# Throttling the GpSimd queue's indirect gathers and scatters with periodic waits on their landing semaphores

A Trainium2 kernel in raw Bass, reviewed for correctness before it was run.

## The reference

~~~python
import numpy as np
import jax
import jax.numpy as jnp
def _softmax(x, axis=-1):
    return jax.nn.softmax(x, axis=axis)
def _gelu(x):
    return jax.nn.gelu(x, approximate=True)
def _silu(x):
    return jax.nn.silu(x)
def _sigmoid(x):
    return jax.nn.sigmoid(x)
def _layernorm(x, axis=-1, eps=1e-05):
    m = jnp.mean(x, axis=axis, keepdims=True)
    v = jnp.var(x, axis=axis, keepdims=True)
    return (x - m) / jnp.sqrt(v + eps)
def _scatter_add(tgt, idx, src, axis=0):
    return tgt.at[idx].add(src)
def _segment_sum(src, seg, n):
    return jax.ops.segment_sum(src, seg, n)
kernel_name = 'mk_gnn_resnorm_d1_gnn_r64_b99fca'
def setup_inputs(seed: int=0):
    np.random.seed(seed)
    _w = jnp.asarray
    def _rec_inputs():
        import jax
        import jax.numpy as jnp
        _gk = jax.random.key(seed)
        x = -0.000202 + 1 * jax.random.normal(jax.random.fold_in(_gk, 1), (100000, 128), jnp.float32)
        src = jax.random.randint(jax.random.fold_in(_gk, 2), (25000,), 0, 100000, jnp.int32)
        dst = jnp.minimum((100000 * jax.random.uniform(jax.random.fold_in(_gk, 3), (25000,)) ** 2.0).astype(jnp.int32), 99999)
        _o = jnp.argsort(dst, stable=True)
        src = src[_o]
        dst = dst[_o]
        edge_attr_128 = -5.16925e-05 + 1.00005 * jax.random.normal(jax.random.fold_in(_gk, 11), (25000, 128), jnp.float32)
        edge_weight1 = jax.random.uniform(jax.random.fold_in(_gk, 13), (25000, 1), jnp.float32, 0.0, 0.999999)
        return (x, src, dst, edge_attr_128, edge_weight1)
    x, src, dst, edge_attr_128, edge_weight1 = _rec_inputs()
    def _L0_gnn_setup():
        import jax, jax.numpy as jnp
        import numpy as np
        N_NODES = 50000
        N_EDGES = 12500
        IN_CH = 128
        OUT_CH = 128
        EDGE_DIM = 128
        key = jax.random.key(seed)
        ks = jax.random.split(key, 10)
        x = jax.random.normal(ks[0], (N_NODES, IN_CH), dtype=jnp.float32)
        edge_index = jax.random.randint(ks[1], (2, N_EDGES), 0, N_NODES, dtype=jnp.int64)
        edge_attr = jax.random.normal(ks[2], (N_EDGES, EDGE_DIM), dtype=jnp.float32)
        conf = jax.random.uniform(ks[3], (N_EDGES, 1), dtype=jnp.float32)
        d_in = IN_CH * 2 + EDGE_DIM
        s1 = 1.0 / np.sqrt(d_in)
        s2 = 1.0 / np.sqrt(OUT_CH)
        s3 = 1.0 / np.sqrt(OUT_CH + 1)
        W1 = jax.random.uniform(ks[4], (d_in, OUT_CH), jnp.float32, -s1, s1)
        b1 = jax.random.uniform(ks[5], (OUT_CH,), jnp.float32, -s1, s1)
        W2 = jax.random.uniform(ks[6], (OUT_CH, OUT_CH), jnp.float32, -s2, s2)
        b2 = jax.random.uniform(ks[7], (OUT_CH,), jnp.float32, -s2, s2)
        Wa = jax.random.uniform(ks[8], (OUT_CH + 1, 1), jnp.float32, -s3, s3)
        ba = jax.random.uniform(ks[9], (1,), jnp.float32, -s3, s3)
        return {'x': x, 'edge_index': edge_index, 'edge_attr': edge_attr, 'calibrated_vlm_conf': conf, 'W1': W1, 'b1': b1, 'W2': W2, 'b2': b2, 'Wa': Wa, 'ba': ba}
    _L0_gnn_all = _L0_gnn_setup()
    _L0_gnn_in = {k: v for k, v in _L0_gnn_all.items() if k in ('W1', 'b1', 'W2', 'b2', 'Wa', 'ba')}
    del _L0_gnn_all
    return {'x': x, 'src': src, 'dst': dst, 'edge_attr_128': edge_attr_128, 'edge_weight1': edge_weight1, 'L0_gnn_W1': _L0_gnn_in['W1'], 'L0_gnn_b1': _L0_gnn_in['b1'], 'L0_gnn_W2': _L0_gnn_in['W2'], 'L0_gnn_b2': _L0_gnn_in['b2'], 'L0_gnn_Wa': _L0_gnn_in['Wa'], 'L0_gnn_ba': _L0_gnn_in['ba']}
def reference(x, src, dst, edge_attr_128, edge_weight1, L0_gnn_W1, L0_gnn_b1, L0_gnn_W2, L0_gnn_b2, L0_gnn_Wa, L0_gnn_ba):
    import jax
    import jax.numpy as jnp
    def _L0_gnn_ref(x, edge_index, edge_attr, calibrated_vlm_conf, W1, b1, W2, b2, Wa, ba):
        import jax, jax.numpy as jnp
        import numpy as np
        N_NODES = 50000
        N_EDGES = 12500
        IN_CH = 128
        OUT_CH = 128
        EDGE_DIM = 128
        row, col = (edge_index[0], edge_index[1])
        src, tgt = (x[row], x[col])
        msg_input = jnp.concatenate([src, tgt, edge_attr], axis=-1)
        h = jax.nn.relu(msg_input @ W1 + b1)
        msg = h @ W2 + b2
        attn_input = jnp.concatenate([msg, calibrated_vlm_conf], axis=-1)
        attn_weight = jax.nn.sigmoid(attn_input @ Wa + ba)
        gated_msg = msg * attn_weight
        out = jax.ops.segment_sum(gated_msg, col, num_segments=x.shape[0])
        return out
    edge_index = jnp.stack([src, dst])
    x = _layernorm(x + _L0_gnn_ref(x, edge_index, edge_attr_128, edge_weight1, L0_gnn_W1, L0_gnn_b1, L0_gnn_W2, L0_gnn_b2, L0_gnn_Wa, L0_gnn_ba), axis=-1)
    return x
_drawn_inputs = setup_inputs
def setup_inputs(seed=0):
    import zlib
    import numpy as np
    out = dict(_drawn_inputs(seed))
    spreads = {}
    factors = {'edge_weight1': 8.0, 'L0_gnn_b1': 8.0, 'L0_gnn_b2': 3.398, 'L0_gnn_Wa': 8.0}
    for name, (base, spread) in spreads.items():
        noise = np.random.default_rng([zlib.crc32(name.encode()), seed]).standard_normal(out[name].shape)
        drawn = base * np.exp(spread * noise) if base else spread * noise
        out[name] = jnp.asarray(drawn.astype(out[name].dtype))
    for name, factor in factors.items():
        out[name] = (out[name] * factor).astype(out[name].dtype)
    return out
~~~

## The kernel before

This version passed the check below.

Parts that the change does not touch are left out, as marked.

~~~python
from contextlib import ExitStack
import concourse.bass as bass
from concourse import mybir
from concourse.alu_op_type import AluOpType as ALU
ACT = mybir.ActivationFunctionType
F32 = mybir.dt.float32
I32 = mybir.dt.int32
AX_X = mybir.AxisListType.X
P = 128
EPS = 1e-5
FAR = 1 << 20
G = 4
RING = 4
SLOTS = 6
TRIO = 3
ROWS = 11
STATS = 6
DT = 64
DG = DT // G
LISTS = 3
LT = 44
LG = LT // G
E0 = DT * P
LIST_E = LT * P
HEAD_T = 8
NB = 91
ND = NB * P
CHUNK = ROWS * P
KG = (1, 1, 1, 1, 2, 2, 2, 2, 2, 2, 3, 3, 3, 3, 3, 4)
KA = (1, 2, 2, 2, 2, 3, 3, 3, 3, 3, 4, 4, 4, 4, 4, 4)
LOW = 48
FINAL = {15: 91, 14: 91, 13: 70, 12: 70, 11: 70, 10: 70, 9: 37, 8: 37, 7: 37, 6: 37,
         5: 14, 4: 14, 3: 14, 2: 4, 1: 4, 0: 4}
V_LOW = 77
LIST_CHUNKS = (15, 39, 63)
S_, D_ = "list", "near"
STEPS = (
    [(S_, 0), (S_, 1), (D_, 15), (S_, 2), (S_, 3), (D_, 14)] + [(S_, i) for i in range(4, 11)]
    + [(S_, 11), (S_, 12), (D_, 13), (S_, 13), (S_, 14), (D_, 12), (S_, 15), (S_, 16), (D_, 11),
       (S_, 17), (S_, 18), (D_, 10), (S_, 19), (S_, 20), (D_, 9), (S_, 21), (D_, 8)]
    + [(S_, 22), (S_, 23), (D_, 7), (S_, 24), (S_, 25), (D_, 6), (S_, 26), (S_, 27), (D_, 5),
       (S_, 28), (S_, 29), (D_, 4), (S_, 30), (S_, 31), (D_, 3), (S_, 32), (D_, 2)]
    + [(D_, 1), (D_, 0)])
K = len(STEPS)
STEP_OF = {at: k for k, at in enumerate(STEPS)}
SCATTERS = {15: (0, 1), 18: (2, 3), 21: (4, 5), 24: (6, 7), 27: (8, 9), 29: (10,),
            32: (11, 12), 35: (13, 14), 38: (15, 16), 41: (17, 18), 44: (19, 20), 46: (21,),
            48: tuple(range(22, 33))}
STASH_G = 14
NEAR_OUT = {4: (77, 91), 5: (70, 77), 13: (59, 70), 14: (48, 59), 15: (37, 48), 19: (26, 37),
            20: (14, 26), 23: (4, 14), 25: (0, 4)}
NEAR_BATCHES = tuple(sorted(NEAR_OUT))
BATCHES = 26
HEAD_STEP = {l: STEP_OF[(S_, LG * (l + 1) - 1)] + 1 for l in range(LISTS)}
TAIL_STEP = {l: STEP_OF[(S_, LG * l)] + 1 for l in range(1, LISTS)}
V_STEP = 7
ACT_ROWS = (7, 7, 8)
NEAR_ACT = 6
BESIDE = 8
SSTEPS = 13
RSQRT_BITS = 0x5F3759DF
def near_number(g):
    return DG - 1 - g
def step_near(n):
    return STEP_OF[(D_, DG - 1 - n)]
def is_list(k):
    return 0 <= k < K and STEPS[k][0] == S_
def is_near(k):
    return 0 <= k < K and STEPS[k][0] == D_
def half_of(n, widths):
    return 8 * (n % 2) if widths[DG - 1 - n] <= 2 else 0
def before_in_buffer(n, widths):
    alone = n == 0 or widths[DG - 1 - n] > 2 or widths[DG - n] > 2
    return n if alone else n - 1
def sum_uses():
    uses = []
    for k in range(K + 1):
        if is_near(k - 1):
            uses += [(D_, near_number(STEPS[k - 1][1]), j) for j in range(G)]
        if k == V_STEP:
            uses.append(("v",))
        for l in range(LISTS):
            if k == TAIL_STEP.get(l):
                uses.append(("tail", l))
            if k == HEAD_STEP[l]:
                uses.append(("head", l))
    return {u: i for i, u in enumerate(uses)}
USE = sum_uses()
USES = list(USE)
EXTRAS = [u for u in USES if u[0] != D_]
def list_groups_of(b):
    return [STEPS[k - 1][1] for k in (2 * b - 1, 2 * b) if is_list(k - 1)]
def columns(b):
    at, n = {}, 0
    if 3 * b < 63:
        at["nodes"] = n
        n += TRIO * ROWS
    for i in list_groups_of(b):
        at[i] = n
        n += G
    if b in NEAR_OUT:
        at["near"] = n
        n += NEAR_OUT[b][1] - NEAR_OUT[b][0]
    return at, n
COLS = [columns(b)[0] for b in range(BATCHES)]
WIDTH = [columns(b)[1] for b in range(BATCHES)]
WIDEST = max(WIDTH)
NEAR_IN = {0: (76, 91), 1: (62, 76), 2: (48, 62), 6: (32, 48), 8: (16, 32), 10: (0, 16)}
NEAR_PIECES = 3
ADDED_BEFORE = {4: 2, 5: 2, 13: 6, 14: 6, 15: 6, 19: 10, 20: 10, 23: 13, 25: 16}
def stats_of(b):
    return (TRIO if "nodes" in COLS[b] else 0) + len(list_groups_of(b)) + (b in NEAR_OUT)
STATS_BEFORE = [sum(stats_of(b) for b in range(n)) for n in range(BATCHES + 1)]
def build(nc, x, src, dstw, attr, conf, W1, b1, W2, b2, Wa, ba, out):
    N, F = x.shape
    T = src.shape[1]
    assert src.shape[0] == P and F == P and T == DT + LISTS * LT
    CHUNKS = -(-(N - ND) // CHUNK)
    assert CHUNKS == 63
    REST_P = (N - ND - (CHUNKS - 1) * CHUNK) // ROWS
    assert (CHUNKS - 1) * CHUNK + REST_P * ROWS == N - ND
    ROOT = float(F) ** 0.5
    with ExitStack() as ctx:
        def sb(name, shape, dt=F32):
            return ctx.enter_context(nc.sbuf_tensor(name, shape, dt))
        def psum(name, shape):
            return ctx.enter_context(nc.psum_tensor(name, shape, F32))
        def sem(name):
            return ctx.enter_context(nc.semaphore(name))
        def sems(name, n):
            return [sem(f"{name}{i}") for i in range(n)]
        ident = sb("ident", [P, P])
        upper = sb("upper", [P, P])
        shift = sb("shift", [P, P])
        corner = sb("corner", [P, P])
        ones_all = sb("ones_all", [P, P])
        w1 = sb("w1", [P, 3, F])
        b1_col = sb("b1_col", [P, 1])
        w2x = sb("w2x", [P, F + 1])
        b2_all = sb("b2_all", [P, F + 1])
        b2_col = sb("b2_col", [P, 1])
        wa_col = sb("wa_col", [P, 1])
        wa_conf = sb("wa_conf", [P, 1])
        ba_all = sb("ba_all", [P, 1])
        lin_const = sb("lin_const", [P, 1])
        src_list = sb("src_list", [P, LISTS, LT], I32)
        dst_list = sb("dst_list", [P, LISTS, LT], I32)
        src_near = sb("src_near", [P, DT], I32)
        row_idx = sb("row_idx", [P, LISTS, LT], I32)
        keep = sb("keep", [P, LISTS, LT])
        is_head = sb("is_head", [P, LISTS, LT])
        lin = sb("lin", [P, T])
        node_of = sb("node_of", [P, DT, 4])
        in_block = sb("in_block", [P, DT])
        v_match = sb("v_match", [1, P])
        base_row = sb("base_row", [1, DT], I32)
        block_row = sb("block_row", [1, DT + 1], I32)
        unsorted = sb("unsorted", [1, 1], I32)
        iota = sb("iota", [P, 4 * P])
        rows_src = sb("rows_src", [P, RING, G, F])
        rows_dst = sb("rows_dst", [P, RING, G, F])
        attr_in = sb("attr_in", [P, RING, G, F])
        near_dst = sb("near_dst", [P, 2, G * P], I32)
        near_x = sb("near_x", [P, 16, F])
# ... lines 165 to 174 left out
        tail = sb("tail", [P, 2, F])
        stash = sb("stash", [P, STASH_G * G, F])
        near = sb("near", [P, NB, F])
        nodes = sb("nodes", [P, SLOTS, ROWS, F])
# ... lines 179 to 185 left out
        LW = LISTS * (LT + 2)
        dst_win = at(0, LW, I32).rearrange("p (l w) -> p l w", l=LISTS)
        dst_f = at(256, LW).rearrange("p (l w) -> p l w", l=LISTS)
        skip = at(512, LISTS * LT).rearrange("p (l t) -> p l t", l=LISTS)
        long_head = at(768, LISTS * (LT - HEAD_T))
        long_sum = at(900, 4)
        dst_all = at(1024, T + 2, I32)
# ... lines 193 to 195 left out
        near_rows_f = at(2304, 2 * P)
        conf_list = at(2816, LISTS * LT).rearrange("p (l t) -> p l t", l=LISTS)
        w2_turned = at(3072, P)
        firsts = at(3328, DT + 1, I32)
# ... lines 200 to 237 left out
        line = nc.dram_tensor("line", (P * T + 2,), I32, kind="Internal").ap()
        sums_by_node = nc.dram_tensor("sums_by_node", (N, F), F32, kind="Internal").ap()
# ... lines 240 to 272 left out
        lin_ready = sem("lin_ready")
        src_got = sems("src_got", RING)
        dst_got = sems("dst_got", RING)
        attr_landed = sems("attr_landed", RING)
        near_dst_landed = sems("near_dst_landed", 2)
        near_x_landed = sems("near_x_landed", 2)
# ... lines 279 to 307 left out
        out_ready = sem("out_ready")
        scattered = sems("scattered", STASH_G)
        extra_taken = sem("extra_taken")
        head_step = sem("head_step")
# ... lines 312 to 337 left out
        block = ctx.enter_context(nc.Block())
        def wait(eng, semaphore, value):
            if value > 0:
                eng.wait_ge(semaphore, value)
        def chunk_parts(c):
            return REST_P if c == CHUNKS - 1 else P
# ... lines 344 to 351 left out
        def runs(flat, first, width):
            return bass.AP(flat.tensor, first, [[LT, P], [LIST_E, LISTS], [1, width]])
        def list_slot(i):
            return (i % STASH_G) * G
        def table(t, i):
            return t[:, i // LG, (i % LG) * G:(i % LG) * G + G]
        def column(t, i, j):
            return t[:, i // LG, (i % LG) * G + j:(i % LG) * G + j + 1]
        def attr_of(k):
            kind, i = STEPS[k]
            if kind == D_:
                return attr[i * G * P:(i + 1) * G * P].rearrange("(j p) f -> p j f", p=P)
            first = E0 + (i // LG) * LIST_E
            runs_of = attr[first:first + LIST_E].rearrange("(p t) f -> p t f", p=P)
            return runs_of[:, (i % LG) * G:(i % LG) * G + G]
        @block.sync
        def _(sp):
            src_flat = src.rearrange("p t -> (p t)")
            conf_flat = conf.rearrange("p t -> (p t)")
            sp.dma_start(src_list[:], runs(src, E0, LT)).then_inc(src_in, 16)
            sp.dma_start(line[0:P * T].rearrange("(p t) -> p t", p=P), dstw[:, 0:T]).then_inc(line_in, 16)
            sp.dma_start(line[P * T:P * T + 2].rearrange("(u t) -> u t", u=1), dstw[P - 1:P, T:T + 2]
                         ).then_inc(line_in, 16)
            def load_nodes(c):
                n = chunk_parts(c)
                sp.dma_start(nodes[0:n, c % SLOTS], chunk_of(x, c)).then_inc(x_landed[c % SLOTS], 16)
            def load_attr(k):
                sp.dma_start(attr_in[:, k % RING], attr_of(k)).then_inc(attr_landed[k % RING], 16)
            sp.dma_start(near_rows[0:DT, P:2 * P].bitcast(I32), src_flat[0:E0].rearrange("(t e) -> t e", e=P)
                         ).then_inc(near_in, 16)
            sp.dma_start(near_rows[0:DT, 2 * P:3 * P], conf_flat[0:E0].rearrange("(t e) -> t e", e=P)
                         ).then_inc(near_in, 16)
            load_attr(0)
            load_nodes(0)
            sp.wait_ge(line_in, 32)
            sp.dma_start(dst_win, runs(line, E0, LT + 2)).then_inc(dst_in, 16)
            sp.dma_start(near_rows[0:DT, 0:P].bitcast(I32), line[1:1 + E0].rearrange("(t e) -> t e", e=P)
                         ).then_inc(near_in, 16)
            sp.dma_start(firsts[0:1, :], bass.AP(line.tensor, 1, [[0, 1], [P, DT + 1]]),
                         allow_slow_non_contiguous=True).then_inc(picks_in, 16)
            sp.dma_start(finals[0:1, :], bass.AP(line.tensor, P, [[0, 1], [P, 152]]),
                         allow_slow_non_contiguous=True).then_inc(picks_in, 16)
            consts = [
                (w1[:], W1.rearrange("(c k) o -> k c o", c=3)),
                (b1_col[:], b1.rearrange("(o u) -> o u", u=1)),
                (w2x[:, 0:F], W2),
                (b2_all[:, 0:F], b2.rearrange("(u o) -> u o", u=1).partition_broadcast(P)),
                (b2_col[:], b2.rearrange("(o u) -> o u", u=1)),
                (wa_col[:], Wa[0:F, :]),
                (wa_conf[:], Wa[F:F + 1, :].partition_broadcast(P)),
                (ba_all[:], ba.rearrange("(u o) -> u o", u=1).partition_broadcast(P)),
            ]
            for dst, source in consts:
                sp.dma_start(dst, source).then_inc(consts_in, 16)
            sp.dma_start(conf_list, runs(conf, E0, LT)).then_inc(conf_in, 16)
            sp.dma_start(dst_all, dstw).then_inc(all_in, 16)
            def load_near_dst(n):
                g = DG - 1 - n
                wait(sp, pick_ready, n - 1)
                sp.dma_start(near_dst[:, n % 2, :], bass.AP(line.tensor, 1 + g * G * P, [[0, P], [1, G * P]])
                             ).then_inc(near_dst_landed[n % 2], 16)
            def load_near_x(n):
                g = DG - 1 - n
                at_ = half_of(n, KG)
                done = before_in_buffer(n, KG)
                if done:
                    sp.wait_ge(turned_ps_ready, 3 * step_near(done - 1) + 2)
                sp.wait_ge(near_tables, 1)
                for j in range(G):
                    base = sp.value_load(base_row[0:1, g * G + j:g * G + j + 1], min_val=0, max_val=N - 4 * P)
                    sp.dma_start(near_x[:, at_ + j * KG[g]:at_ + (j + 1) * KG[g], :],
                                 x[bass.ds(base, P * KG[g]), :].rearrange("(p k) f -> p k f", k=KG[g])
                                 ).then_inc(near_x_landed[n % 2], 16)
            def store_nodes(c):
                u, nth = c % SLOTS, c // SLOTS + 1
                n = chunk_parts(c)
                sp.wait_ge(act_normed[u], nth)
                sp.wait_ge(dve_normed[u], nth)
                sp.dma_start(chunk_of(out, c), nodes[0:n, u]).then_inc(stored[u], 16)
            def reload_nodes(c):
                wait(sp, stored[c % SLOTS], 16 * (c // SLOTS))
                load_nodes(c)
            def store_near(b):
                q = NEAR_BATCHES.index(b)
                low, high = NEAR_OUT[b]
                sp.wait_ge(near_act_normed, q + 1)
                sp.wait_ge(near_dve_normed, q + 1)
                sp.dma_start(blocks_of(out, low, high), near[:, low:high, :]).then_inc(near_stored[q], 16)
            load_near_dst(0)
            load_near_dst(1)
            for c in (1, 2):
                load_nodes(c)
            for k in range(1, RING):
                load_attr(k)
            load_near_x(0)
            def load_near(k):
                if k not in NEAR_IN:
                    return
                low, high = NEAR_IN[k]
                sp.dma_start(near[:, low:high, :], blocks_of(x, low, high)).then_inc(near_landed[low < LOW], 16)
            for k in range(K + 2):
                if k + RING < K:
                    sp.wait_ge(turned_ps_ready, 3 * (k + 1))
                    load_attr(k + RING)
                if is_near(k + 3) and near_number(STEPS[k + 3][1]) > 1:
                    load_near_dst(near_number(STEPS[k + 3][1]))
                if is_near(k + 2) and k > 0:
                    load_near_x(near_number(STEPS[k + 2][1]))
                if k % 2 == 0:
                    for i in (0, 1):
                        if chunk_of_batch(k // 2 + 1, i) is not None:
                            reload_nodes(chunk_of_batch(k // 2 + 1, i))
                    load_near(k)
                    if chunk_of_batch(k // 2 - 1, 2) is not None:
                        store_nodes(chunk_of_batch(k // 2 - 1, 2))
                    if k // 2 - 1 in NEAR_OUT:
                        store_near(k // 2 - 1)
                else:
                    if chunk_of_batch((k + 1) // 2, 2) is not None:
                        reload_nodes(chunk_of_batch((k + 1) // 2, 2))
                    load_near(k)
                    for i in (0, 1):
                        if chunk_of_batch((k - 1) // 2, i) is not None:
                            store_nodes(chunk_of_batch((k - 1) // 2, i))
            store_near(BATCHES - 1)
            def general(sp):
                sp.wait_ge(any_start, 1)
                sp.dma_start(g_src, src).then_inc(any_tables, 16)
                sp.dma_start(g_dst, dstw).then_inc(any_tables, 16)
                sp.dma_start(g_lin, conf).then_inc(any_tables, 16)
                sp.wait_ge(any_zeroed, 1)
                zeros = nodes[:, 0]
                for c in range(CHUNKS):
                    sp.dma_start(chunk_of(sums_by_node, c), zeros[0:chunk_parts(c)]).then_inc(any_cleared, 16)
                sp.dma_start(blocks_of(sums_by_node, 0, NB), near[:]).then_inc(any_cleared, 16)
                attr_cols = attr.rearrange("(p t) f -> p t f", p=P)
                with sp.Fori(1, T + 1) as nth:
                    sp.wait_ge(any_start, nth)
                    sp.dma_start(attr_in[:, 0, 0, :], attr_cols[:, bass.ds(nth - 1, 1), :].rearrange("p u f -> p (u f)")
                                 ).then_inc(any_attr, 16)
            sp.wait_ge(flag_ready, 1)
            with sp.If(sp.value_load(unsorted[0:1, 0:1], min_val=0, max_val=1) > 0):
                general(sp)
            sp.nop()
        @block.gpsimd
        def _(pool):
            pool.memset(ident[:], 0.0).then_inc(pool_const, 1)
            pool.memset(shift[:], 0.0).then_inc(pool_const, 1)
            pool.memset(corner[:], 0.0).then_inc(pool_const, 1)
            pool.memset(upper[:], 1.0).then_inc(pool_const, 1)
            pool.memset(ones_all[:], 1.0).then_inc(pool_const, 1)
            pool.wait_ge(pool_const, 5)
            pool.affine_select(out=ident[:], in_=ident[:], compare_op=ALU.not_equal, fill=1.0, base=0,
                               pattern=[[-1, P]], channel_multiplier=1).then_inc(pool_const, 1)
            pool.affine_select(out=upper[:], in_=upper[:], compare_op=ALU.is_gt, fill=0.0, base=0,
                               pattern=[[1, P]], channel_multiplier=-1).then_inc(pool_const, 1)
            pool.affine_select(out=shift[:], in_=shift[:], compare_op=ALU.not_equal, fill=1.0, base=-1,
                               pattern=[[-1, P]], channel_multiplier=1).then_inc(pool_const, 1)
            pool.affine_select(out=corner[:], in_=corner[:], compare_op=ALU.not_equal, fill=1.0, base=1 - P,
                               pattern=[[-1, P]], channel_multiplier=1).then_inc(pool_const, 1)
            def gather_src(k):
                kind, i = STEPS[k]
                if k >= RING:
                    pool.wait_ge(turned_ps_ready, 3 * (k - RING) + 1)
                idx = table(src_list, i) if kind == S_ else src_near[:, i * G:(i + 1) * G]
                for j in range(G):
                    pool.indirect_dma_start(
                        out=rows_src[:, k % RING, j, :], out_offset=None, in_=x[:, :],
                        in_offset=bass.IndirectOffsetOnAxis(ap=idx[:, j:j + 1], axis=0),
                    ).then_inc(src_got[k % RING], 16)
            def gather_dst(i):
                if i >= RING:
                    pool.wait_ge(stashed, i - RING + 1)
                for j in range(G):
                    pool.indirect_dma_start(
                        out=rows_dst[:, i % RING, j, :], out_offset=None, in_=x[:, :],
                        in_offset=bass.IndirectOffsetOnAxis(ap=column(dst_list, i, j), axis=0),
                    ).then_inc(dst_got[i % RING], 16)
            def scatter(i):
                pool.wait_ge(out_ready, i + 1)
                for j in range(G):
                    pool.indirect_dma_start(
                        out=out[:, :], out_offset=bass.IndirectOffsetOnAxis(ap=column(row_idx, i, j), axis=0),
                        in_=stash[:, list_slot(i) + j, :], in_offset=None, bounds_check=last_node, oob_is_err=False,
                    ).then_inc(scattered[i % STASH_G], 16)
            last_node = pool.to_reg(N - 1)
            pool.wait_ge(src_in, 16)
            gather_src(0)
            gather_src(1)
            pool.wait_ge(dst_idx_ready, 1)
            gather_dst(0)
            gather_dst(1)
            for k in range(2, K):
                if k == 2:
                    pool.wait_ge(near_idx_ready, 1)
                gather_src(k)
                if is_list(k):
                    gather_dst(STEPS[k][1])
                for i in SCATTERS.get(k, ()):
                    if i in (0, 11, 22):
                        for u in range(SLOTS):
                            pool.wait_ge(stored[u], 16 * len(range(u, LIST_CHUNKS[i // LG], SLOTS)))
                    if i == 0:
                        pool.wait_ge(list_ready, 2)
                        pool.wait_ge(near_stored[0], 16)
                    scatter(i)
            for g in range(STASH_G):
                pool.wait_ge(scattered[g], 16 * G * len(range(g, LISTS * LG, STASH_G)))
            for q in range(len(NEAR_BATCHES)):
                pool.wait_ge(near_stored[q], 16)
            def get(to, source, idx, semaphore):
                pool.indirect_dma_start(
                    out=to, out_offset=None, in_=source[:, :],
                    in_offset=bass.IndirectOffsetOnAxis(ap=idx, axis=0)).then_inc(semaphore, 16)
            def put(to, idx, rows_, semaphore):
                pool.indirect_dma_start(
                    out=to[:, :], out_offset=bass.IndirectOffsetOnAxis(ap=idx, axis=0),
                    in_=rows_, in_offset=None, bounds_check=N - 1, oob_is_err=False).then_inc(semaphore, 16)
            def general():
                pool.sem_inc(any_start, 1)
                pool.wait_ge(any_cleared, 16 * (CHUNKS + 1))
                with pool.Fori(1, T + 1) as nth:
                    pool.wait_ge(pool_const, 9)
                    pool.wait_ge(any_idx_ready, nth)
                    get(rows_src[:, 0, 0, :], x, any_src[:, 0:1], any_got)
                    get(rows_dst[:, 0, 0, :], x, any_get[:, 0:1], any_got)
                    get(g_sum, sums_by_node, any_get[:, 0:1], any_got)
                    pool.wait_ge(pool_const, 9)
                    pool.wait_ge(any_new, nth)
                    put(sums_by_node, any_put[:, 0:1], g_new, any_put_done)
                    pool.wait_ge(any_put_done, nth * 16)
                    pool.sem_inc(any_start, 1)
                with pool.Fori(1, T + 1) as nth:
                    pool.wait_ge(pool_const, 9)
                    pool.wait_ge(all_idx_ready, nth)
                    get(g_sum, sums_by_node, any_get[:, 0:1], all_got)
                    get(g_x, x, any_get[:, 0:1], all_got)
                    pool.wait_ge(pool_const, 9)
                    pool.wait_ge(all_ready, nth)
                    put(out, any_put[:, 0:1], g_out, all_written)
                pool.wait_ge(all_written, 16 * T)
            pool.wait_ge(flag_ready, 1)
            with pool.If(pool.value_load(unsorted[0:1, 0:1], min_val=0, max_val=1) > 0):
                general()
            pool.nop()
        @block.scalar
        def _(act):
            def turn(k):
                for c in range(3):
                    act.wait_ge(turned_ps_ready, 3 * k + c + 1)
                    act.activation(turned[:, k % 2, c], turn_ps[:, c], ACT.Copy).then_inc(turned_ready, 1)
            def relu(k):
                act.wait_ge(hid_ps_ready, k + 1)
                act.activation(hid[:, k % 2], hid_ps[:], ACT.Relu, bias=b1_col[:, 0:1]).then_inc(hid_ready, 1)
            def gates(k):
                act.wait_ge(logit_ready, k + 1)
                act.activation(weight[:, k % 2], logit[:, k % 2], ACT.Sigmoid).then_inc(weight_ready, 1)
                act.wait_ge(raw_ready, k + 1)
                act.wait_ge(weight_ready, k + 1)
                for j in range(G):
                    act.activation(gated[:, k % 2, j, :], raw[:, k % 2, j, :], ACT.Copy,
                                   scale=weight[:, k % 2, j:j + 1]).then_inc(gated_ready, 1)
            def norm(row, b, col, parts=P):
                return act.activation(row, row, ACT.Identity, scale=sc[0:parts, b % 2, 0, col:col + 1],
                                      bias=sc[0:parts, b % 2, 1, col:col + 1])
            def norm_chunk(b, i):
                c = chunk_of_batch(b, i)
                if c is None:
                    return
                act.wait_ge(scale_ready, 2 * (b + 1))
                n = chunk_parts(c)
                for r in range(ACT_ROWS[i]):
                    last = norm(nodes[0:n, c % SLOTS, r, :], b, COLS[b]["nodes"] + i * ROWS + r, n)
                last.then_inc(act_normed[c % SLOTS], 1)
            def norm_list(b, i):
                act.wait_ge(scale_ready, 2 * (b + 1))
                for j in range(G):
                    row = stash[:, list_slot(i) + j, :]
                    last = norm(row, b, COLS[b][i] + j)
                last.then_inc(out_ready, 1)
            def norm_near(b):
                act.wait_ge(scale_ready, 2 * (b + 1))
                low, high = NEAR_OUT[b]
                for r in range(min(NEAR_ACT, high - low)):
                    last = norm(near[:, low + r, :], b, COLS[b]["near"] + r)
                last.then_inc(near_act_normed, 1)
            act.wait_ge(consts_in, 16 * 8)
            turn(0)
            for k in range(K + 3):
                if k < K:
                    relu(k)
                if k + 1 < K:
                    turn(k + 1)
                b = (k - 1) // 2
                if k % 2:
                    norm_chunk(b, 0)
                elif k:
                    norm_chunk(b, 2)
                if k < K:
                    gates(k)
                if k == 0 or b >= BATCHES:
                    continue
                if k % 2:
                    norm_chunk(b, 1)
                    for i in list_groups_of(b)[:1]:
                        norm_list(b, i)
                    if b in NEAR_OUT:
                        norm_near(b)
                else:
                    for i in list_groups_of(b)[1:]:
                        norm_list(b, i)
                    act.sem_inc(scale_free, 1)
            def general():
                with act.Fori(1, T + 1) as nth:
                    act.wait_ge(any_turn_ps, nth)
                    for c in range(3):
                        last = act.activation(turned[:, 0, c, 0:P], turn_ps[:, c, 0:P], ACT.Copy)
                    last.then_inc(any_turned, 1)
                    act.wait_ge(any_hid_ps, nth)
                    act.activation(hid[:, 0, 0:P], hid_ps[:, 0:P], ACT.Relu, bias=b1_col[:, 0:1]).then_inc(any_hid, 1)
                    act.wait_ge(any_raw, nth)
                    act.activation(any_weight[:], g_raw[:, F:F + 1], ACT.Sigmoid, bias=any_lin[:, 0:1]
                                   ).then_inc(any_weighed, 1)
                    act.wait_ge(any_weighed, nth)
                    act.activation(g_gated, g_raw[:, 0:F], ACT.Copy, scale=any_weight[:, 0:1]).then_inc(any_gated, 1)
            act.wait_ge(flag_ready, 1)
            with act.If(act.value_load(unsorted[0:1, 0:1], min_val=0, max_val=1) > 0):
                general()
            act.nop()
        @block.tensor
        def _(pe):
# ... lines 683 to 700 left out
            def turn(k):
                kind, i = STEPS[k]
                s = k % RING
                pe.wait_ge(src_got[s], 16 * G * (k // RING + 1))
                for j in range(G):
                    last = pe.transpose(turn_ps[:, 0, j * P:(j + 1) * P], rows_src[:, s, j, :], ident[:])
                last.then_inc(turned_ps_ready, 1)
                if kind == S_:
                    pe.wait_ge(dst_got[i % RING], 16 * G * (i // RING + 1))
                    for j in range(G):
                        last = pe.transpose(turn_ps[:, 1, j * P:(j + 1) * P], rows_dst[:, i % RING, j, :], ident[:])
                else:
                    n = near_number(i)
# ... lines 714 to 721 left out
                last.then_inc(turned_ps_ready, 1)
                pe.wait_ge(attr_landed[s], 16 * (k // RING + 1))
                for j in range(G):
                    last = pe.transpose(turn_ps[:, 2, j * P:(j + 1) * P], attr_in[:, s, j, :], ident[:])
# ... lines 726 to 779 left out
            for k in range(K + 1):
# ... lines 781 to 787 left out
                if k == V_STEP:
                    sum_v()
                for l in range(LISTS):
                    if k == TAIL_STEP.get(l):
                        sum_tail(l)
# ... lines 793 to 819 left out
        def _(dve):
# ... lines 821 to 844 left out
            step(dve.tensor_tensor(skip, d, after, ALU.is_equal))
            step(dve.tensor_tensor(is_head[:], d, prev.to_broadcast([P, LISTS, LT]), ALU.is_equal))
            settle()
            step(dve.memset(is_head[0:1, 1:LISTS, :], 0.0))
            step(dve.memset(skip[0:P - 1, :, LT - 1:LT], 0.0))
            settle()
            step(dve.tensor_tensor(skip, skip, is_head[:], ALU.add))
            step(dve.scalar_tensor_tensor(long_head.rearrange("p (l t) -> p l t", l=LISTS), d[:, :, HEAD_T:LT],
                                          float(N), is_head[:, :, HEAD_T:LT], ALU.is_lt, ALU.mult))
            settle()
# ... lines 855 to 923 left out
            dve.wait_ge(conf_in, 16)
            dve.tensor_scalar(lin[:, 0:LISTS * LT], conf_list.rearrange("p l t -> p (l t)"), wa_conf[:, 0:1],
                              lin_const[:, 0:1], ALU.mult, ALU.add).then_inc(lin_ready, 1)
            dve.tensor_scalar(lin[:, LISTS * LT:T], msg_ps[:, 1, 2 * DT:3 * DT], wa_conf[:, 0:1],
                              lin_const[:, 0:1], ALU.mult, ALU.add).then_inc(lin_ready, 1)
            dve.wait_ge(spread_ps, 1)
# ... lines 930 to 1045 left out
            def sum_list(k, beside):
                i = STEPS[k][1]
                l, a = i // LG, i % 2
                base = G * i
                dve.wait_ge(gated_ready, G * k + 1)
                for j in range(G):
                    t = (i % LG) * G + j
                    dve.wait_ge(gated_ready, G * k + j + 1)
                    wait(dve, acc_ready, base + j)
# ... lines 1055 to 1077 left out
                dve.wait_ge(acc_ready, base + G)
                if i % LG == LG - 1 and l < LISTS - 1:
                    dve.tensor_copy(tail[:, l, :], acc[:, a, G - 1, :]).then_inc(tail_saved, 1)
                if i >= STASH_G:
                    dve.wait_ge(scattered[i % STASH_G], 16 * G * (i // STASH_G))
                rows_ = stash[:, list_slot(i):list_slot(i) + G, :]
                if i % LG < LG - 1:
                    dve.tensor_tensor(rows_, acc[:, a], rows_dst[:, i % RING], ALU.add).then_inc(stashed, 1)
                else:
                    last_row = stash[:, list_slot(i) + G - 1, :]
                    use = USE[("head", l)]
                    dve.tensor_tensor(rows_, acc[:, a], rows_dst[:, i % RING], ALU.add).then_inc(head_step, 1)
                    dve.wait_ge(head_step, l + 1)
                    dve.wait_ge(sum_ready, use + 1)
# ... lines 1092 to 1134 left out
            def add_bias(k):
                kind, i = STEPS[k]
                first = (LISTS * LT if kind == D_ else 0) + i * G
                dve.wait_ge(msg_ready, k + 1)
                if k == 0:
# ... lines 1140 to 1257 left out
def kernel(x, src, dst, edge_attr_128, edge_weight1, L0_gnn_W1, L0_gnn_b1, L0_gnn_W2, L0_gnn_b2, L0_gnn_Wa,
# ... lines 1259 to 1262 left out
    N, F = x.shape
    E = src.shape[0]
    T = -(-E // (P * G)) * G
# ... lines 1266 to 1279 left out
    args = [nc.dram_tensor(n, a.shape, mybir.dt.from_np(a.dtype), kind="ExternalInput").ap()
            for n, a in arrays.items()]
    out = nc.dram_tensor("out", (N, F), F32, kind="ExternalOutput").ap()
# ... lines 1283 to 1286 left out
~~~

## The change

The GpSimd engine issues indirect gathers and scatters in groups of four, and up to now it ran ahead of the DMA engines as far as ring space allowed. The change counts the indirect DMAs begun and, after every `PAUSE = 8`, holds the queue until all but `HELD = 2` of the newest group have landed. This bounds the backlog of row-sized descriptors, so that node loads, stores and edge loads on other queues get their share. The last `LAST = 6` list groups scatter without a pause, so the end of the kernel is not delayed.

~~~diff
--- before.py
+++ after.py
@@ -11,8 +11,11 @@
 FAR = 1 << 20
 G = 4
 RING = 4
 SLOTS = 6
+PAUSE = 8
+HELD = 2
+LAST = 6
 TRIO = 3
 ROWS = 11
 STATS = 6
 DT = 64
@@ -508,8 +511,14 @@
             pool.affine_select(out=shift[:], in_=shift[:], compare_op=ALU.not_equal, fill=1.0, base=-1,
                                pattern=[[-1, P]], channel_multiplier=1).then_inc(pool_const, 1)
             pool.affine_select(out=corner[:], in_=corner[:], compare_op=ALU.not_equal, fill=1.0, base=1 - P,
                                pattern=[[-1, P]], channel_multiplier=1).then_inc(pool_const, 1)
+            begun = [0]
+            def pause(landed, value):
+                begun[0] += G
+                if begun[0] >= PAUSE:
+                    begun[0] = 0
+                    pool.wait_ge(landed, value - 16 * HELD)
             def gather_src(k):
                 kind, i = STEPS[k]
                 if k >= RING:
                     pool.wait_ge(turned_ps_ready, 3 * (k - RING) + 1)
@@ -518,23 +527,27 @@
                     pool.indirect_dma_start(
                         out=rows_src[:, k % RING, j, :], out_offset=None, in_=x[:, :],
                         in_offset=bass.IndirectOffsetOnAxis(ap=idx[:, j:j + 1], axis=0),
                     ).then_inc(src_got[k % RING], 16)
+                pause(src_got[k % RING], 16 * G * (k // RING + 1))
             def gather_dst(i):
                 if i >= RING:
                     pool.wait_ge(stashed, i - RING + 1)
                 for j in range(G):
                     pool.indirect_dma_start(
                         out=rows_dst[:, i % RING, j, :], out_offset=None, in_=x[:, :],
                         in_offset=bass.IndirectOffsetOnAxis(ap=column(dst_list, i, j), axis=0),
                     ).then_inc(dst_got[i % RING], 16)
+                pause(dst_got[i % RING], 16 * G * (i // RING + 1))
             def scatter(i):
                 pool.wait_ge(out_ready, i + 1)
                 for j in range(G):
                     pool.indirect_dma_start(
                         out=out[:, :], out_offset=bass.IndirectOffsetOnAxis(ap=column(row_idx, i, j), axis=0),
                         in_=stash[:, list_slot(i) + j, :], in_offset=None, bounds_check=last_node, oob_is_err=False,
                     ).then_inc(scattered[i % STASH_G], 16)
+                if i < LISTS * LG - LAST:
+                    pause(scattered[i % STASH_G], 16 * G * (i // STASH_G + 1))
             last_node = pool.to_reg(N - 1)
             pool.wait_ge(src_in, 16)
             gather_src(0)
             gather_src(1)
~~~

## The check

The check is the build for the chip, then a run in the instruction-level simulator with its race detector on. The run must end, and the outputs must be finite and agree with the reference within bounds. The ways it can end:

A. it passes
B. a data race: two accesses to the same memory (SBUF, PSUM or DRAM) that nothing orders, a PSUM bank conflict among them
C. a semaphore race: a wait that different increments can meet, or an increment or clear that is not ordered with a wait and can change what the wait sees
D. deadlock or hang: instructions wait on each other for ever, whether the build finds the cycle, the simulator stops, or the run times out
E. NaN or inf turns up in an output or on the way
F. wrong values: finite, but they differ from the reference by more than the check allows
G. a read of memory that was never written or still holds another tile's data, or an access out of bounds
H. the build refuses the kernel: no space, an operand or instruction that the hardware rules do not allow, or a check of the builder such as low-precision accumulation
I. the chip stops the program with an error

## The review, before the run

The change only adds waits on the pool queue. No buffer, address, shape or arithmetic is altered, so the risks are deadlock and the meaning of the new waits.

**Counts.** `begun[0]` is Python state at build time, and each call adds `G = 4`, so every second group that calls `pause` emits a wait.
- `gather_src(0)` brings it to 4. `gather_src(1)` brings it to 8 and emits `pool.wait_ge(src_got[1], 64 - 32)`.
- `gather_dst(0)` and `gather_dst(1)` then emit `dst_got[1] >= 32`.
- `src_got` rounds use `k // RING + 1`, `dst_got` uses `i // RING + 1`, and `scattered` uses `i // STASH_G + 1`. These match the totals that PE, DVE and the closing pool loop wait for.

**Deadlock.** Each pause waits for DMAs that the pool has already started. They need nothing further from any engine, and the target is 32 below what has been issued. Scatters with out-of-range rows must already count in full, because the old closing loop waits for `16 * G * len(...)`. No cycle found.

**Earlier rounds on the same semaphore.**
- `gather_src(k)` first waits for `turned_ps_ready` at `3 * (k - RING) + 1`. PE reaches that only after `src_got[s]` held the full previous round.
- `gather_dst(i)` waits for `stashed`, behind PE's and DVE's use of that ring slot.
- `scatter(i)` for `i >= 14` comes after DVE's `scattered[i % STASH_G] >= 64 * (i // STASH_G)`.

So old rounds are complete, and only the current four DMAs are open.

**Data.** Readers keep their full waits. PE keeps `pe.wait_ge(src_got[s], 16 * G * (k // RING + 1))`, and a stash slot is rewritten only after all four scatters. Nothing reads data on the strength of a pause, so there is no new memory race, unwritten read or wrong value. PSUM and numerics are untouched.

**Least trust: `pool.wait_ge(landed, value - 16 * HELD)`.** Take the first pause. Four gathers are in flight, each adding 16 to `src_got[1]`, and the wait is for 32 of 64.
- Any two of the four can satisfy it: 0 and 1, 0 and 2, 2 and 3, and so on.
- At the level of single engines, fractions of all four can sum to 32.
- No wait stands between the four issues, so nothing orders their increments against each other. The increments of the remaining two are unordered with the wait.

The Trainium skill's page "DMA: Bandwidth & Descriptors" says that DMAs from one issuing queue do not complete in order, and that a threshold below the full sum of DMAs sharing a semaphore does not tell which transfer landed. Program order on the pool queue is therefore no rescue.

The old kernel avoids this form in the code shown. `src_got`, `dst_got` and `attr_landed` have one semaphore per ring slot, and `scattered` one per stash group. `near_stored` has one per batch. `near_landed` is split in two, apparently so that each half can be waited for as a whole. Where several DMAs share a semaphore with no wait between them, the visible waits ask for all of them, as in `consts_in, 16 * 8` and `line_in, 32`. The pause is the first visible wait for part of a concurrent group.

It is harmless as a throttle, since the pool needs only a number. A race detector that judges the wait itself would still object, at the first pause after `gather_src(1)`. It would pass only if the detector treats DMAs of one pool queue as finishing in order.

With `HELD = 0`, the wait would be for all 64 and unambiguous.

Chances: A 26%, B 2%, C 67%, D 2%, E 0.5%, F 1%, G 0.5%, H 0.5%, I 0.5%.

Forecast: C

## The result

The version failed with a semaphore race.

~~~text
SemaphoreRace: Pool (I-1610) waits for semaphore $128 src_got1 >= 32, which can be met by Pool (I-1599) (incremented it to 16), Pool (I-1602) (incremented it to 32) and also by Pool (I-1605) (incremented it to 48), Pool (I-1608) (incremented it to 64): on hardware the wait may pass after either.
~~~

## The repair

A later version passed the same check. Against the failing version:

~~~diff
--- before.py
+++ after.py
@@ -6,21 +6,19 @@
 F32 = mybir.dt.float32
 I32 = mybir.dt.int32
 AX_X = mybir.AxisListType.X
 P = 128
 EPS = 1e-5
 FAR = 1 << 20
 G = 4
 RING = 4
 SLOTS = 6
-PAUSE = 8
-HELD = 2
-LAST = 6
+PAUSE = 2
 TRIO = 3
 ROWS = 11
 STATS = 6
 DT = 64
 DG = DT // G
 LISTS = 3
 LT = 44
 LG = LT // G
 E0 = DT * P
@@ -506,53 +504,58 @@
             pool.wait_ge(pool_const, 5)
             pool.affine_select(out=ident[:], in_=ident[:], compare_op=ALU.not_equal, fill=1.0, base=0,
                                pattern=[[-1, P]], channel_multiplier=1).then_inc(pool_const, 1)
             pool.affine_select(out=upper[:], in_=upper[:], compare_op=ALU.is_gt, fill=0.0, base=0,
                                pattern=[[1, P]], channel_multiplier=-1).then_inc(pool_const, 1)
             pool.affine_select(out=shift[:], in_=shift[:], compare_op=ALU.not_equal, fill=1.0, base=-1,
                                pattern=[[-1, P]], channel_multiplier=1).then_inc(pool_const, 1)
             pool.affine_select(out=corner[:], in_=corner[:], compare_op=ALU.not_equal, fill=1.0, base=1 - P,
                                pattern=[[-1, P]], channel_multiplier=1).then_inc(pool_const, 1)
-            begun = [0]
-            def pause(landed, value):
-                begun[0] += G
-                if begun[0] >= PAUSE:
-                    begun[0] = 0
-                    pool.wait_ge(landed, value - 16 * HELD)
+            groups = [0]
+            group_before = []
+            def pause(j):
+                if j == G // 2 and groups[0] % PAUSE == PAUSE - 1:
+                    landed, value = group_before[-1]
+                    pool.wait_ge(landed, value)
+            def group_begun(landed, value):
+                groups[0] += 1
+                group_before.append((landed, value))
             def gather_src(k):
                 kind, i = STEPS[k]
                 if k >= RING:
                     pool.wait_ge(turned_ps_ready, 3 * (k - RING) + 1)
                 idx = table(src_list, i) if kind == S_ else src_near[:, i * G:(i + 1) * G]
                 for j in range(G):
+                    pause(j)
                     pool.indirect_dma_start(
                         out=rows_src[:, k % RING, j, :], out_offset=None, in_=x[:, :],
                         in_offset=bass.IndirectOffsetOnAxis(ap=idx[:, j:j + 1], axis=0),
                     ).then_inc(src_got[k % RING], 16)
-                pause(src_got[k % RING], 16 * G * (k // RING + 1))
+                group_begun(src_got[k % RING], 16 * G * (k // RING + 1))
             def gather_dst(i):
                 if i >= RING:
                     pool.wait_ge(stashed, i - RING + 1)
                 for j in range(G):
+                    pause(j)
                     pool.indirect_dma_start(
                         out=rows_dst[:, i % RING, j, :], out_offset=None, in_=x[:, :],
                         in_offset=bass.IndirectOffsetOnAxis(ap=column(dst_list, i, j), axis=0),
                     ).then_inc(dst_got[i % RING], 16)
-                pause(dst_got[i % RING], 16 * G * (i // RING + 1))
+                group_begun(dst_got[i % RING], 16 * G * (i // RING + 1))
             def scatter(i):
                 pool.wait_ge(out_ready, i + 1)
                 for j in range(G):
+                    pause(j)
                     pool.indirect_dma_start(
                         out=out[:, :], out_offset=bass.IndirectOffsetOnAxis(ap=column(row_idx, i, j), axis=0),
                         in_=stash[:, list_slot(i) + j, :], in_offset=None, bounds_check=last_node, oob_is_err=False,
                     ).then_inc(scattered[i % STASH_G], 16)
-                if i < LISTS * LG - LAST:
-                    pause(scattered[i % STASH_G], 16 * G * (i // STASH_G + 1))
+                group_begun(scattered[i % STASH_G], 16 * G * (i // STASH_G + 1))
             last_node = pool.to_reg(N - 1)
             pool.wait_ge(src_in, 16)
             gather_src(0)
             gather_src(1)
             pool.wait_ge(dst_idx_ready, 1)
             gather_dst(0)
             gather_dst(1)
             for k in range(2, K):
                 if k == 2:
~~~

## Which parts matter

Each of these was run through the same check:

- the repair without its part at lines 15 to 17 (from `PAUSE = 8`) of the failing version: passed the check
- the repair without its part at lines 536 to 536 (from `pool.indirect_dma_start(`) of the failing version: passed the check

## Why

**The fault.** The cause is the wait inside `pause`, `pool.wait_ge(landed, value - 16 * HELD)`, together with its place after a group's four DMAs.

In `gather_src`, all four `pool.indirect_dma_start` calls of a group add 16 to one semaphore through `.then_inc(src_got[k % RING], 16)`. No wait stands between the four calls, so all four can be in flight together and nothing fixes the order in which they finish.

**The arithmetic.** `begun[0]` grows by `G = 4` per group. `gather_src(0)` brings it to 4, and `pause` emits nothing. `gather_src(1)` brings it to 8, which meets `begun[0] >= PAUSE`, so a wait is emitted with `landed = src_got[1]` and `value = 16 * 4 * (1 // 4 + 1) = 64`. With `HELD = 2` the threshold is 64 - 32 = 32.

The message shows this wait. It names `src_got1 >= 32` and four Pool increments that take the semaphore to 16, 32, 48 and 64. A total of 64 is the first round of `src_got[1]`, which belongs to `gather_src(1)`. I-1599, I-1602, I-1605 and I-1608 are therefore its four gathers, and I-1610 is the pause behind them. In issue order the first two gathers meet the wait. The last two carry increments that nothing orders after it, so they can meet it as well, and the checker refuses the wait.

**What the repair does.** `pause(j)` now runs inside the group, before the DMA of index `j`, and acts only at `j == G // 2`. It takes `landed, value = group_before[-1]` and waits for that value unreduced.

`group_begun` records the full total of the previous group, for example 64 on `src_got[0]` while `gather_src(1)` is half issued. A full total needs every increment of that group, so no subset meets it. Neighbouring groups use different semaphores: another ring slot, another stash slot or another family. The two DMAs already begun in the current group therefore cannot contribute.

This cures the ambiguity and does not merely silence the report. The throttle's aim survives in part: after a pause the group before the current one has landed, and two DMAs of the current group may be open. With `PAUSE = 2` every other group's total is not waited for by any pause.

**What does not matter.** The edit of the constants is not needed for the repair to pass, although `HELD = 2` is what made the failing threshold a partial one. The repair without its change at `PAUSE = 8`, `HELD = 2` and `LAST = 6` passed. There `PAUSE` counts groups, so keeping 8 only makes pauses rarer, and the other two names are unused.

The `pause(j)` inserted in `gather_dst` is not needed either, since the repair without it passed. Leaving it out only drops some pauses. The removal of the `i < LISTS * LG - LAST` guard in `scatter` does not bear on the reported wait, though no run isolates it.

**What stays open.** The message reports one race. The pauses on `dst_got` and `scattered` have the same form and should be refused too, but no run shows it. Setting `HELD = 0` in the failing version would also make each wait ask for a full total; that is not run, and it would drain the whole group at each pause. No timing is shown for any version.

## On a chip

Probably only the checker objects: readers keep their full-count waits, such as `16 * G * (k // RING + 1)` in PE's `turn`, and the pool needs the pause only as a throttle. By the Trainium skill's page "DMA: Bandwidth & Descriptors", each DMA's 16 is a sum of separate engine completions, so 32 can be reached by parts of all four gathers. The pause would then not say which gathers have landed, or that any of them has landed whole; no code shown relies on that.

## The review in hindsight

The review was right in letter, cause and place. The deciding step was to put numbers on the first pause: four gathers in flight, each adding 16 to `src_got[1]`, against a wait for 32 of 64, with the remark that "No wait stands between the four issues". It did not let program order on the pool queue stand in for completion order.

It also separated the two questions the change raises. It found the data safe because the readers' waits were untouched, and still held the wait itself to be ambiguous.

Its remaining doubt was whether the detector treats DMAs of one pool queue as finishing in order. The message settles that: the third and fourth gathers of the same queue are named as able to meet the wait.

Its suggested form, a wait for all 64, has the same principle as the repair. The repair applies it to the previous group, so that two DMAs stay in flight. No real flaw shows.

## What to carry to other kernels

When a change adds a wait on a semaphore that several in-flight DMAs increment, compare the threshold with the sum of everything that may have been issued on it before the wait passes. A threshold below that sum may be met by different subsets of the DMAs still in flight, and issuing all the DMAs from one queue does not order their completions. To keep some DMAs in flight behind a throttle, wait for the full total of an earlier group on its own semaphore instead of a partial count of the current one. A wait that guards no data is still checked.
